# A change to a kernel

A Trainium2 kernel in raw Bass. Each change is traced through the code before it is run; then its result is given, and at the end why.

## The inputs

From the reference program:

~~~python
kernel_name = 'mk_adaln_d1_jaxref_r8_7e6d00'
_drawn_inputs = setup_inputs
def setup_inputs(seed: int=0):
    np.random.seed(seed)
    _w = jnp.asarray
    def _L0_attn_setup():
        import jax, jax.numpy as jnp
        import numpy as np
        B, S, D = (8, 256, 128)
        EPS = 1e-07
        def _loc_weights(steps):
            idx = jnp.arange(steps)
            location = jnp.abs(idx[None, :] - idx[:, None]).astype(jnp.float32)
            lw = 1.0 / (location + EPS) * (location != 0).astype(jnp.float32)
            return lw
        key = jax.random.key(seed)
        kx, kw = jax.random.split(key)
        x = jax.random.normal(kx, (B, S, D), dtype=jnp.float32)
        limit = float(np.sqrt(6.0 / (D + D)))
        W = jax.random.uniform(kw, (D, D), dtype=jnp.float32, minval=-limit, maxval=limit)
        b = jnp.zeros((D,), dtype=jnp.float32)
        return {'x': x, 'W': W, 'b': b}
    _L0_attn_in = _L0_attn_setup()
    def _L0_ffn_setup():
        import jax, jax.numpy as jnp
        import numpy as np
        D_MODEL, D_FF, N_EXPERTS, TOP_K = (128, 512, 8, 2)
        BATCH, SEQ = (2, 256)
        key = jax.random.key(seed)
        ks = jax.random.split(key, 10)
        s = 0.02
        return {'x': jax.random.normal(ks[0], (BATCH, SEQ, D_MODEL), jnp.float32), 'Wg': jax.random.normal(ks[1], (D_MODEL, N_EXPERTS), jnp.float32) * s, 'W1': jax.random.normal(ks[2], (N_EXPERTS, D_MODEL, D_FF), jnp.float32) * s, 'b1': jnp.zeros((N_EXPERTS, D_FF), jnp.float32), 'W2': jax.random.normal(ks[3], (N_EXPERTS, D_FF, D_MODEL), jnp.float32) * s, 'b2': jnp.zeros((N_EXPERTS, D_MODEL), jnp.float32), 'Ws1': jax.random.normal(ks[4], (D_MODEL, D_FF), jnp.float32) * s, 'bs1': jnp.zeros((D_FF,), jnp.float32), 'Ws2': jax.random.normal(ks[5], (D_FF, D_MODEL), jnp.float32) * s, 'bs2': jnp.zeros((D_MODEL,), jnp.float32)}
    _L0_ffn_in = _L0_ffn_setup()
    _L0_c = _w((lambda *s: np.random.randn(*s).astype(np.float32) * 0.05)(8, 128))
    _L0_wmod = _w((lambda *s: np.random.randn(*s).astype(np.float32) * 0.05)(128, 6 * 128) * 128 ** (-0.5))
    _d = {'L0_attn_x': _L0_attn_in['x'], 'L0_attn_W': _L0_attn_in['W'], 'L0_attn_b': _L0_attn_in['b'], 'L0_ffn_Wg': _L0_ffn_in['Wg'], 'L0_ffn_W1': _L0_ffn_in['W1'], 'L0_ffn_b1': _L0_ffn_in['b1'], 'L0_ffn_W2': _L0_ffn_in['W2'], 'L0_ffn_b2': _L0_ffn_in['b2'], 'L0_ffn_Ws1': _L0_ffn_in['Ws1'], 'L0_ffn_bs1': _L0_ffn_in['bs1'], 'L0_ffn_Ws2': _L0_ffn_in['Ws2'], 'L0_ffn_bs2': _L0_ffn_in['bs2'], 'L0_c': _L0_c, 'L0_wmod': _L0_wmod}
    _x0 = _d['L0_attn_x']
    _d['L0_attn_x'] = jax.random.normal(jax.random.fold_in(jax.random.key(seed), 1), (8, 1024, 128), dtype=_x0.dtype)
    del _x0
    return _d
def setup_inputs(seed=0):
    import zlib
    import numpy as np
    out = dict(_drawn_inputs(seed))
    spreads = {'L0_attn_b': (0.0, 0.8),
     'L0_ffn_b1': (0.0, 0.8),
     'L0_ffn_b2': (0.0, 0.462),
     'L0_ffn_bs1': (0.0, 0.8),
     'L0_ffn_bs2': (0.0, 0.336)}
    factors = {'L0_attn_W': 8.0,
     'L0_ffn_Wg': 2.872,
     'L0_ffn_W1': 5.207,
     'L0_ffn_W2': 4.073,
     'L0_ffn_Ws1': 3.706,
     'L0_ffn_Ws2': 2.849}
    for name, (base, spread) in spreads.items():
        noise = np.random.default_rng([zlib.crc32(name.encode()), seed]).standard_normal(out[name].shape)
        drawn = base * np.exp(spread * noise) if base else spread * noise
        out[name] = jnp.asarray(drawn.astype(out[name].dtype))
    for name, factor in factors.items():
        out[name] = (out[name] * factor).astype(out[name].dtype)
    return out
~~~

## The kernel

This version passes the check below. Parts that the changes do not touch are left out, as marked.

~~~python
from contextlib import ExitStack
import numpy as np
import concourse.bass as bass
from concourse import mybir
F32 = mybir.dt.float32
F32R = mybir.dt.float32r
I32 = mybir.dt.int32
U32 = mybir.dt.uint32
ALU = mybir.AluOpType
ACT = mybir.ActivationFunctionType
AX = mybir.AxisListType
P = 128
B, S, D = 8, 1024, 128
G = S // P
T = B * S
E, F = 8, 512
C = F // P
TILE = 512
SMALL = 256
K = TILE // P
REGION = T + SMALL
ROW = D + 2
# ... lines 23 to 25 left out
SPARE = E * REGION
X_ROWS = SPARE + SMALL
# ... lines 28 to 32 left out
EPS_ATT = 1e-7
# ... lines 34 to 53 left out
class Chain:
    def __init__(self, eng, sem, start):
        self.eng, self.sem, self.start, self.n = eng, sem, start, 0
    def __call__(self, ins, wait=True):
        ins.then_inc(self.sem, 1)
        self.n += 1
        if wait:
            self.eng.wait_ge(self.sem, self.now())
    def now(self):
        return self.start + self.n
def adaln_moe(nc, x, c_t, wmod, w_att, b_att, wg, packs, out):
    with ExitStack() as ctx:
        def sb(name, shape, dt=F32):
            return ctx.enter_context(nc.sbuf_tensor(name, shape, dt))
        def ps(name, shape):
            return ctx.enter_context(nc.psum_tensor(name, shape, F32))
        def sem(name):
            return ctx.enter_context(nc.semaphore(name))
        rows_x = nc.dram_tensor("rows_x", [X_ROWS, ROW], F32).ap()
# ... lines 73 to 75 left out
        before = sb("before", [P, P])
# ... lines 77 to 92 left out
        mod = sb("mod", [P, B, 5, D])
# ... lines 94 to 105 left out
        xhat, xhat2 = (rows_all[:, i * S:(i + 1) * S].rearrange("p (g d) -> p g d", g=G) for i in range(2))
        h2_ts = rows_all[:, 2 * S:3 * S]
        row_2 = rows_all[:, 3 * S:3 * S + G * ROW].rearrange("p (g r) -> p g r", g=G)
        w_exp = [w_ring[:, i * PACK:(i + 1) * PACK] for i in range(RING)]
        w_exp += [rows_all[:, i * PACK:(i + 1) * PACK] for i in range(CYCLE - RING)]
        half_sign = xhat2
# ... lines 112 to 121 left out
        row_1 = sb("row_1", [P, G, ROW])
        last_1 = work[:, 4 * S:4 * S + G * ROW].rearrange("p (g r) -> p g r", g=G)
        last_2 = work[:, 4 * S + G * ROW:4 * S + 2 * G * ROW].rearrange("p (g r) -> p g r", g=G)
        logits = sb("logits", [P, G, E])
        top_v = sb("top_v", [P, G, E])
        top_i = sb("top_i", [P, G, E], U32)
        top_f = sb("top_f", [P, G, E])
# ... lines 129 to 140 stand in the diff
        w_first = sb("w_first", [P, G])
        w_second = sb("w_second", [P, G])
        count = sb("count", [P, E])
        rest = sb("rest", [P, E])
        count_i = sb("count_i", [P, E], I32)
        tiles_i = sb("tiles_i", [P, E], I32)
# ... lines 147 to 152 left out
        table_e = sb("table_e", [P, LARGE_TILES, 2], I32)
        table_r = sb("table_r", [P, LARGE_TILES, 2], I32)
        pad_at = sb("pad_at", [P, E], I32)
        small_at = RING * K * ROW
# ... lines 157 to 162 stand in the diff
            tile_x.append(small_rows[i].rearrange("p (k r) -> p k r", r=ROW))
        tags = [sb(f"tags{i}", [P, rows_of(i) // P, 2]) for i in range(CYCLE)]
# ... lines 165 to 213 left out
        score_used = sem("score_used")
        tanh_done = sem("tanh_done")
        exp_done = sem("exp_done")
        prob_ready = sem("prob_ready")
# ... lines 218 to 227 left out
        ln2_h = sem("ln2_h")
        second_rows = sem("second_rows")
        last_second = sem("last_second")
# ... lines 231 to 235 left out
        route_step = sem("route_step")
        chosen_ready = sem("chosen_ready")
        gap_ready = sem("gap_ready")
        gap_exp = sem("gap_exp")
        rank_ps_ready = sem("rank_ps_ready")
        rank_used = sem("rank_used")
        carried = sem("carried")
        slots_ready = sem("slots_ready")
        scattered = sem("scattered")
        total_ps_ready = sem("total_ps_ready")
        table_step = sem("table_step")
        counted = sem("counted")
        table_ready = sem("table_ready")
        padded = sem("padded")
# ... lines 250 to 271 left out
        front_stored = sem("front_stored")
        stored = sem("stored")
# ... lines 274 to 280 stand in the diff
        block = ctx.enter_context(nc.Block())
        def wait(eng, on, count):
            if not isinstance(count, int) or count > 0:
                eng.wait_ge(on, count)
        def exists(b):
            return not isinstance(b, int) or 0 <= b < B
# ... lines 287 to 289 left out
        def wait_alone(eng, *waits):
            for on, v in waits:
                if not isinstance(v, int) or v > 0:
                    eng.wait_ge(on, v)
                    eng.sem_inc(places_passed, 1)
        @block.sync
        def _(sp):
            for b in range(B):
                sp.dma_start(res[:, b * G:(b + 1) * G, :].rearrange("p g d -> p (g d)"), x_v[:, b, :]).then_inc(x_in[min(b, 2)], 16)
            sp.dma_start(w_shared[:, :], packs[E]).then_inc(shared_loaded, 16)
            def load_weights(j, pos):
                e = sp.value_load(table_e[0:1, :, :].rearrange("p m o -> p (m o)")[:, bass.ds(j, 1)], min_val=0, max_val=E - 1)
                sp.dma_start(w_exp[pos][:, :], packs[bass.ds(e, 1), :, :].rearrange("e p n -> (e p) n")).then_inc(w_loaded[pos], 16)
            def load_rows(j, pos):
                n = rows_of(pos)
                r = sp.value_load(table_r[0:1, :, :].rearrange("p m o -> p (m o)")[:, bass.ds(j, 1)], min_val=0, max_val=X_ROWS - n)
                sp.dma_start(tile_x[pos][:, :, :].rearrange("p k r -> p (k r)"),
                             rows_x[bass.ds(r, n), :].rearrange("(p k) r -> p (k r)", p=P)).then_inc(x_loaded[pos], 16)
            sp.wait_ge(const_ready, 1)
            sp.dma_start(rows_x[SPARE:X_ROWS, :].rearrange("(p k) r -> p (k r)", p=P),
                         pad_rows[:, :, :].rearrange("p k r -> p (k r)")).then_inc(padded, 16)
            sp.wait_ge(counted, 1)
            for e in range(E):
                at = sp.value_load(pad_at[0:1, e:e + 1], min_val=0, max_val=SPARE - SMALL)
                sp.dma_start(rows_x[bass.ds(at, SMALL), :].rearrange("(p k) r -> p (k r)", p=P),
                             pad_rows[:, :, :].rearrange("p k r -> p (k r)")).then_inc(padded, 16)
            sp.wait_ge(table_ready, 1)
            for pos in range(RING):
                load_weights(pos, pos)
            sp.wait_ge(padded, 16 * (E + 1))
            sp.wait_ge(scattered, 16 * 2 * G * B)
            sp.wait_ge(h2t_kept, B)
            for pos in range(RING):
                load_rows(pos, pos)
            for pos in range(RING, CYCLE):
                load_weights(pos, pos)
                load_rows(pos, pos)
            def load(i, pos):
                j = CYCLE * i + pos
                wait_alone(sp, (xt_ps_ready, j - CYCLE + 1), (tagged, j - CYCLE + 1))
                load_rows(j, pos)
                wait_alone(sp, (y_evac, FRONT + j - CYCLE + 1))
                load_weights(j, pos)
            with sp.Fori(1, CYCLES - 1) as i:
# ... lines 334 to 337 left out
            for par in range(RING):
                sp.wait_ge(y_sent[par], sent_in_all(par))
            def load_results(b, half):
                for k in range(2):
                    sp.dma_start(z_half[half][k], z_v[k, bass.ds(b, 1), :, half * TILE:(half + 1) * TILE]
                                 .rearrange("b p n -> (b p) n")).then_inc(z_loaded[half], 16)
            def store(b, half):
                sp.wait_ge(results_added, 2 * b + half + 1 - FRONT)
                sp.wait_ge(fin_ready, 2 * b + half + 1 - FRONT)
                sp.dma_start(out_v[bass.ds(b, 1), :, half * TILE:(half + 1) * TILE].rearrange("b p n -> (b p) n"),
                             res[:, bass.ds(b * G + K * half, K), :].rearrange("p g d -> p (g d)")).then_inc(stored, 16)
# ... lines 349 to 356 left out
            sp.wait_ge(stored, 16 * (SHARED_TILES - FRONT))
        @block.gpsimd
        def _(pool):
# ... lines 360 to 380 left out
            step(nc.gpsimd.memset(h_ones[:, :, :, D:D + 1], 1.0), wait=False)
            pool.wait_ge(const_step, step.now())
# ... lines 383 to 389 stand in the diff
                                allow_small_or_imprecise_dtypes=True), wait=False)
            step(nc.gpsimd.iota(region_at[:, :], pattern=[[REGION, E]], base=0, channel_multiplier=0,
# ... lines 392 to 394 left out
            step(nc.gpsimd.iota(pad_rows[:, :, D:D + 1].bitcast(I32), pattern=[[0, SMALL // P]], base=NOWHERE, channel_multiplier=0))
            nc.gpsimd.tensor_copy(carry[0:1, :], region_at[0:1, :]).then_inc(const_ready, 1)
            def modulation(b0, b1, start):
                pool.wait_ge(mod_evac, 2 * b1)
                step = Chain(pool, mod_step, start)
                for at in (0, 2):
                    shift_, scale = (mod[:, b0:b1, at + i, :] for i in range(2))
                    gate = att_gate[:, b0:b1, :] if at == 0 else mod[:, b0:b1, 4, :]
                    sz = half_sign[:, b0:b1, :]
                    step(nc.gpsimd.tensor_scalar(scale, scale, 1.0, None, ALU.add), wait=False)
# ... lines 405 to 408 left out
                    if at == 0:
                        step(nc.gpsimd.tensor_tensor(scale, scale, gate, ALU.mult), wait=False)
                        step(nc.gpsimd.tensor_tensor(shift_, shift_, gate, ALU.mult))
                return start + step.n
            def gate_rows(b, par):
# ... lines 414 to 416 left out
                scale = mod[:, bass.ds(b, 1), 1, :].to_broadcast([P, G, D])
                shift_ = mod[:, bass.ds(b, 1), 0, :].to_broadcast([P, G, D])
                nc.gpsimd.tensor_tensor(h, xhat[:, :, :], scale, ALU.mult).then_inc(gate_step, 1)
                pool.wait_ge(gate_step, b + 1)
                nc.gpsimd.tensor_tensor(h, h, shift_, ALU.add).then_inc(gated, 1)
# ... lines 422 to 424 left out
                pool.wait_ge(ln2_pool_step, b + 1)
                nc.gpsimd.tensor_tensor(rstd2[:, :], rstd2[:, :], minus_half[:, 0:G], ALU.pow).then_inc(ln2_rstd, 1)
# ... lines 427 to 487 stand in the diff
                for k in range(rows_of(pos) // P):
                    nc.gpsimd.indirect_dma_start(rows_z[:, :], bass.IndirectOffsetOnAxis(ap=tags[pos][:, k, 0:1].bitcast(I32), axis=0),
# ... lines 490 to 498 left out
            def load_front(b, par):
                for k in range(2):
                    nc.gpsimd.dma_start(z_front[par][k], z_v[k, bass.ds(b, 1), :, :].rearrange("b p n -> (b p) n")).then_inc(front_loaded[par], 16)
            def combine_front(b, i, par):
                pool.wait_ge(front_loaded[par], 32 * (i + 1))
                step = Chain(pool, front_step, 3 * b)
                gate = mod[:, bass.ds(b, 1), 4, :].to_broadcast([P, G, D])
# ... lines 506 to 510 left out
                wait_alone(pool, (front_step, step.now()))
# ... lines 512 to 523 left out
        def _(act):
# ... lines 525 to 530 left out
            nc.scalar.activation(silu[:, :], c_sb[:, :], ACT.Exp, scale=-1.0).then_inc(silu_exp, 1)
            act.wait_ge(distance_ready, 1)
            nc.scalar.activation(lw[:, :], lw_mask[:, :], ACT.Abs).then_inc(distance_abs, 1)
            def modulation(n0, n1):
                for n in range(n0, n1):
                    act.wait_ge(mod_ps_ready, n + 1)
                    if n % 2 == 0:
                        nc.scalar.activation(att_gate[:, n // 2, :], value[:, n % 3, 2 * D:3 * D], ACT.Copy)
                        nc.scalar.activation(mod[:, n // 2, 0:2, :].rearrange("p m d -> p (m d)"),
                                             value[:, n % 3, 0:2 * D], ACT.Copy).then_inc(mod_evac, 1)
                    else:
                        nc.scalar.activation(mod[:, n // 2, 2:5, :].rearrange("p m d -> p (m d)"),
                                             value[:, n % 3, 0:3 * D], ACT.Copy).then_inc(mod_evac, 1)
            def normalise(b):
# ... lines 545 to 547 left out
                for g in range(G):
                    at = b * G + g
                    ins = nc.scalar.activation(xhat[:, g, :], res[:, bass.ds(at, 1), :].rearrange("p o d -> p (o d)"), ACT.Identity,
                                               scale=rstd[:, bass.ds(at, 1)], bias=shift[:, bass.ds(at, 1)])
                ins.then_inc(ln1_xhat, 1)
            def transposed(b, par, half, bank=misc[:, :]):
                wait_alone(act, (ht_ps_ready, 2 * b + half + 1))
                at = slice(half * 512, half * 512 + 512)
                nc.scalar.activation(h_f[half], bank, ACT.Identity,
                                     scale=mod_col[:, 2, bass.ds(b, 1)], bias=mod_col[:, 0, bass.ds(b, 1)]).then_inc(ht_ready, 1)
                act.wait_ge(ht_ready, 2 * b + half + 1)
                nc.scalar.activation(h_hi[par][:, at], h_f[half], ACT.Copy).then_inc(h_hi_ready, 1)
# ... lines 560 to 563 left out
            def weights(b, t):
                act.wait_ge(score_used, G * b + t + 1)
                nc.scalar.activation(prob[:, t % 4, :], prob[:, t % 4, :], ACT.Tanh).then_inc(tanh_done, 1)
                act.wait_ge(tanh_done, G * b + t + 1)
# ... lines 568 to 574 stand in the diff
                wait_alone(act, (h2t_ps_ready, 2 * b + half + 1))
                nc.scalar.activation(h2_ts[:, half * 512:half * 512 + 512], bank, ACT.Identity,
                                     scale=mod_col[:, 3, bass.ds(b, 1)], bias=mod_col[:, 1, bass.ds(b, 1)]).then_inc(h2t_staged, 1)
            def keep_h2t(b):
                wait_alone(act, (h2t_staged, 2 * b + 2))
                nc.scalar.activation(h2_t[:, bass.ds(b * S, S)], h2_ts[:, :], ACT.Copy).then_inc(h2t_kept, 1)
# ... lines 581 to 583 left out
            def batch(b, par):
                if exists(b + 1) and not (isinstance(b, int) and b == 0):
                    transposed(b + 1, 1 - par, 0)
                weights(b, 0)
                if isinstance(b, int) and b == 0:
# ... lines 589 to 624 left out
            nc.scalar.activation(watt_hi[:, :], watt_sb[:, :], ACT.Copy).then_inc(watt_hi_ready, 1)
# ... lines 626 to 630 left out
            def split_x(n, par, src):
                wait(act, up_ready, C * (n - 1))
                rows = src.shape[-1]
                nc.scalar.activation(xt_hi[par][:, 0:rows], src, ACT.Copy).then_inc(x_hi_ready, 1)
            def split_w(par, w):
                nc.scalar.activation(w1_hi[par], w[:, 0:F], ACT.Copy).then_inc(w_hi_ready, 1)
# ... lines 637 to 641 left out
            def shared_rows(n):
                return h2_t[:, n * TILE:(n + 1) * TILE]
            act.wait_ge(shared_loaded, 16)
            split_w(0, w_shared)
            split_x(0, 0, shared_rows(0))
            act.wait_ge(score_ready, G * B)
            split_x(1, 1, shared_rows(1))
            gap_exponent(B - 2)
            act.wait_ge(value_step, G * B)
            relu(0, w_shared, 0)
# ... lines 652 to 662 stand in the diff
            keep_h2t(B - 1)
            for n in range(4, FRONT):
                if 5 < n + 1 < FRONT:
                    split_x(n + 1, (n + 1) % 2, shared_rows(n + 1))
# ... lines 667 to 671 left out
            def expert_x(i, pos):
                act.wait_ge(xt_ps_ready, CYCLE * i + pos + 1)
                split_x(FRONT + CYCLE * i + pos, pos % 2, xt_ps[:, 0:rows_of(pos)])
# ... lines 675 to 692 left out
            def split_rows(n, par, tile):
                wait_alone(act, (up_ready, C * (n - 1)))
                nc.scalar.activation(xt_hi[par], h2_t[:, bass.ds(tile * TILE, TILE)], ACT.Copy).then_inc(x_hi_ready, 1)
            def shared(b, half, last=False):
                n = ROW_TILES + 2 * b + half
                relu(n, w_shared, half)
                if not last:
                    split_rows(n + 2, (ROW_TILES + half) % 2, 2 * b + half + 2)
# ... lines 701 to 712 left out
        def _(dve):
            def moments_of(b, st, mom, chain, done, rows):
                step = Chain(dve, chain, b)
                wait_alone(dve, rows, (done, b))
                for g in range(G):
                    ins = nc.vector.bn_stats(st[:, g, :], res[:, bass.ds(b * G + g, 1), :].rearrange("p o d -> p (o d)"))
                step(ins, wait=False)
                wait_alone(dve, (step.sem, step.now()))
                for g in range(G):
                    ins = nc.vector.bn_aggr(mom[:, g, :], st[:, g, :])
                ins.then_inc(done, 1)
# ... lines 724 to 738 left out
            nc.vector.tensor_copy(silu_b[:, :, :], silu[:, :].rearrange("p (b o) -> p b o", o=1).to_broadcast([P, B, P])).then_inc(silu_ready, 1)
# ... lines 740 to 747 left out
            def location_weights(t):
                at = slice((G - 1 - t) * P, (G - t) * P)
                lw_chain(nc.vector.reciprocal(lw[:, at], lw[:, at]))
                lw_chain(nc.vector.scalar_tensor_tensor(out=lw[:, at], in0=lw_mask[:, at], scalar=0.0, in1=lw[:, at], op0=ALU.not_equal, op1=ALU.mult))
            def split_h(b, par, half):
                at = slice(half * 512, half * 512 + 512)
                dve.wait_ge(h_hi_ready, 2 * b + half + 1)
                nc.vector.tensor_tensor(h_lo[par][:, at], h_f[half], h_hi[par][:, at].bitcast(F32), ALU.subtract).then_inc(h_split, 1)
            def split_q(b, par, half, bank=misc[:, :]):
                at = slice(half * 512, half * 512 + 512)
# ... lines 758 to 769 left out
            at = slice((G - 1) * P, (G - 1) * P + S)
# ... lines 771 to 774 left out
            def normalise_2(b, to=xhat2):
                dve.wait_ge(ln2_rstd, b + 1)
                if to is xhat2:
                    wait(dve, ln2_h, b)
                for g in range(G):
                    ins = nc.vector.tensor_scalar(to[:, g, :], res[:, bass.ds(b * G + g, 1), :].rearrange("p o d -> p (o d)"),
                                                  moments2[:, g, 0:1], rstd2[:, g:g + 1], ALU.subtract, ALU.mult)
                ins.then_inc(ln2_xhat, 1)
            def weigh(b, t):
# ... lines 784 to 787 left out
                at = (G - 1 - t) * P
                nc.vector.tensor_tensor(prob[:, t % 4, :].rearrange("p (h n) -> p h n", h=2), score[:, 2 * (t % 2):2 * (t % 2) + 2, :],
                                        lw[:, at:at + S].rearrange("p (h n) -> p h n", h=2), ALU.mult).then_inc(score_used, 1)
            def clear_diagonal(b, t):
                dve.wait_ge(exp_done, G * b + t + 1)
                own = prob[:, t % 4, t * P:(t + 1) * P]
                nc.vector.tensor_tensor(own, own, offdiag[:, :], ALU.mult).then_inc(prob_ready, 1)
            def attend(b):
                dve.wait_ge(value_step, G * b + G)
                step = Chain(dve, att_step, b)
                for i in range(3):
                    n = min(3, G - 3 * i)
                    col = value[:, i, 0:n * (D + 1)].rearrange("p (s d) -> p s d", d=D + 1)[:, :, D]
                    ins = nc.vector.tensor_scalar(den[:, 3 * i:3 * i + n], col, EPS_ATT, None, ALU.add)
                step(ins)
                nc.vector.reciprocal(rden[:, :], den[:, :]).then_inc(rden_ready, 1)
                dve.wait_ge(rden_ready, b + 1)
                for s in range(G):
                    r = res[:, bass.ds(b * G + s, 1), :].rearrange("p o d -> p (o d)")
                    ins = nc.vector.scalar_tensor_tensor(out=r, in0=value_at(s), scalar=rden[:, s:s + 1], in1=r, op0=ALU.mult, op1=ALU.add)
                ins.then_inc(value_used, 1)
            def choose(b):
                dve.wait_ge(logits_ps_ready, b + 1)
                step = Chain(dve, route_step, ROUTE * b)
                nc.vector.tensor_copy(logits[:, :, :].rearrange("p g e -> p (g e)"), misc[:, 0:G * E]).then_inc(logits_ready, 1)
                wait_alone(dve, (logits_ready, b + 1))
                for g in range(G):
                    ins = nc.vector.max(top_v[:, g, :], logits[:, g, :])
                step(ins, wait=False)
                wait_alone(dve, (step.sem, step.now()))
                for g in range(G):
# ... lines 819 to 833 stand in the diff
            def take_ranks(b):
                dve.wait_ge(rank_ps_ready, b + 1)
# ... lines 836 to 843 stand in the diff
                step(nc.vector.tensor_tensor(hot_1[:, :, :], hot_1[:, :, :], place[:, :, :], ALU.mult), wait=False)
                step(nc.vector.tensor_tensor(hot_2[:, :, :], hot_2[:, :, :], place[:, :, :], ALU.mult))
                step(nc.vector.tensor_reduce(slot_f[:, 0, :], hot_1[:, :, :], AX.X, ALU.add), wait=False)
                step(nc.vector.tensor_reduce(slot_f[:, 1, :], hot_2[:, :, :], AX.X, ALU.add))
                dve.wait_ge(gap_exp, b + 1)
                step(nc.vector.tensor_scalar(gap_1[:, :], gap_e[:, :], 1.0, None, ALU.add))
# ... lines 850 to 856 stand in the diff
                step(nc.vector.tensor_scalar(other_rows[:, :, D].bitcast(I32), token_no[:, :], float(T), None, ALU.add))
                nc.vector.tensor_scalar(token_no[:, :], token_no[:, :], float(S), None, ALU.add).then_inc(slots_ready, 1)
                dve.wait_ge(slots_ready, b + 1)
                assert CHOOSE + step.n == ROUTE, step.n
            def split_x(n, par, src):
                dve.wait_ge(x_hi_ready, n + 1)
                rows = src.shape[-1]
                nc.vector.tensor_tensor(xt_lo[par][:, 0:rows], src, xt_hi[par][:, 0:rows].bitcast(F32), ALU.subtract).then_inc(x_split, 1)
            def split_w(m, par, w):
                dve.wait_ge(w_hi_ready, m + 1)
# ... lines 867 to 899 stand in the diff
                weigh(b, 5)
# ... lines 901 to 931 stand in the diff
                dve.wait_ge(ln2_xhat, B)
                dve.wait_ge(h2t_ps_ready, 2 * B)
                dve.wait_ge(score_ready, G * B)
                step = Chain(dve, last_step, 0)
                scale = mod[:, B - 1:B, 3, :].to_broadcast([P, G, D])
                shift_ = mod[:, B - 1:B, 2, :].to_broadcast([P, G, D])
                dve.wait_ge(ln2_h, B - 1)
                step(nc.vector.tensor_tensor(xhat[:, :, :], xhat[:, :, :], scale, ALU.mult))
                nc.vector.tensor_tensor(last_1[:, :, 0:D], xhat[:, :, :], shift_, ALU.add).then_inc(ln2_h, 1)
                nc.vector.tensor_tensor(last_2[:, :, 0:D], xhat[:, :, :], shift_, ALU.add).then_inc(last_second, 1)
            batches(dve, batch)
            def shared(n):
                par, half = n % 2, n % 2
                dve.wait_ge(down_ready, n + 1)
                step = Chain(dve, y_step, 2 * n)
                bias = w_shared[:, B2_AT:PACK].rearrange("p (o d) -> p o d", o=1).to_broadcast([P, K, D])
                step(nc.vector.tensor_tensor(tile_y[par][:, :, :], yacc[par].rearrange("p (k d) -> p k d", k=K), bias, ALU.add))
                gate = mod[:, n // 2:n // 2 + 1, 4, :].to_broadcast([P, K, D])
# ... lines 950 to 967 stand in the diff
            shared(2)
            dve.wait_ge(total_ps_ready, 1)
# ... lines 970 to 976 stand in the diff
            def tiles_up_to(kind, rows, size, rounding):
                step(nc.vector.tensor_scalar(count_i[:, :], rows[:, :], float(rounding), None, ALU.add))
                step(nc.vector.tensor_scalar(tiles_i[:, :], count_i[:, :], size.bit_length() - 1, None, ALU.arith_shift_right))
                sum_of = [sums[:, kind, i, :] for i in range(4)]
                step(nc.vector.tensor_copy(sum_of[0][:, own], tiles_i[:, :]))
                for i in range(3):
                    by = slice(E // 2 - 2 ** i, E // 2 + E - 2 ** i)
                    step(nc.vector.tensor_tensor(sum_of[i + 1][:, own], sum_of[i][:, own], sum_of[i][:, by], ALU.add))
                return sum_of[3]
            def fill_table(kind, ends, size, limit):
# ... lines 987 to 989 left out
                ends_b = ends[:, own].rearrange("p (o e) -> p o e", o=1).to_broadcast([P, LARGE_TILES, E])
                step_b = row_step[:, :].rearrange("p (o e) -> p o e", o=1).to_broadcast([P, LARGE_TILES, E])
# ... lines 992 to 1000 left out
            step(nc.vector.tensor_scalar(ends[:, own], ends[:, own], float(LARGE_TILES), None, ALU.min), wait=False)
# ... lines 1002 to 1036 left out
            def weigh_expert(i, pos):
# ... lines 1038 to 1040 left out
                for k in range(groups):
                    ins = nc.vector.tensor_scalar(tile_y[par][:, k, :], tile_y[par][:, k, :], tags[pos][:, k, 1:2], None, ALU.mult)
                ins.then_inc(y_ready, 1)
# ... lines 1044 to 1069 left out
            def evacuate(b, half):
# ... lines 1071 to 1076 left out
                wait(dve, results_added, 2 * b + half + 1 - FRONT if not isinstance(b, int) or 2 * b + half > FRONT else 0)
# ... lines 1078 to 1115 left out
        def _(pe):
            pe.wait_ge(cond_loaded, 32)
            pe.wait_ge(silu_ready, 1)
            for i, m in enumerate((0, 3, 1, 4)):
                ins = nc.tensor.matmul(misc[:, i * B:(i + 1) * B], wmod_sb[:, m * D:(m + 1) * D], silu[:, :], start=True, stop=True)
            ins.then_inc(col_ps_ready, 1)
# ... lines 1122 to 1129 left out
            def misc_rows(src, half, bank=misc):
                for k in range(4):
                    ins = nc.tensor.transpose(bank[:, k * P:(k + 1) * P], src[:, 4 * half + k, :], ident[:, :])
# ... lines 1133 to 1145 left out
            def queries(b, par, half, bank=misc):
# ... lines 1147 to 1149 left out
                at = slice(half * 512, half * 512 + 512)
                product(bank[:, :], (watt_hi[:, :], watt_lo[:, :]), (h_hi[par][:, at], h_lo[par][:, at])).then_inc(qt_ps_ready, 1)
            def scores(b, par, t):
                if t == 0:
                    pe.wait_ge(qt_ready, 2 * b + 2)
                wait(pe, score_used, G * b + t - 1)
                keys = slice(t * P, (t + 1) * P)
                for half in range(2):
                    at = slice(half * 512, half * 512 + 512)
                    ins = product(score[:, 2 * (t % 2) + half, :], (h_hi[par][:, keys], h_lo[par][:, keys]), (q_hi[par][:, at], q_lo[par][:, at]))
                ins.then_inc(score_ready, 1)
            def values(b, par, t):
                pe.wait_ge(prob_ready, G * b + t + 1)
# ... lines 1163 to 1165 left out
                for s in range(G):
                    c0 = (s % 3) * (D + 1)
                    ins = nc.tensor.matmul(value[:, s // 3, c0:c0 + D + 1], prob[:, t % 4, s * P:(s + 1) * P], h_ones[:, par, t, :],
                                           start=(t == 0 and s % 3 == 0), stop=(t == G - 1), skip_group_check=True)
                ins.then_inc(value_step, 1)
# ... lines 1171 to 1175 left out
            def gate_logits(b):
                pe.wait_ge(h2t_staged, 2 * b + 2)
                for g in range(G):
                    ins = nc.tensor.matmul(misc[:, g * E:(g + 1) * E], h2_ts[:, g * P:(g + 1) * P], wg_sb[:, :], start=True, stop=True)
                ins.then_inc(logits_ps_ready, 1)
# ... lines 1181 to 1243 left out
            def up(n, m, x_par, w_par, rows=TILE, first=False):
                pe.wait_ge(w_split, m + 1)
                pe.wait_ge(x_split, n + 1)
                for c in range(C):
                    if not first:
                        pe.wait_ge(hidden_ready, C * (n - 1) + c + 1)
                    at = slice(c * P, (c + 1) * P)
                    product(score[:, c, 0:rows], (w1_hi[w_par][:, at], w1_lo[w_par][:, at]),
                            (xt_hi[x_par][:, 0:rows], xt_lo[x_par][:, 0:rows])).then_inc(up_ready, 1)
            def down(n, w, par, rows=TILE, first=False):
                if not first:
                    pe.wait_ge(y_evac, n - 1)
                for c in range(C):
                    pe.wait_ge(hidden_ready, C * n + c + 1)
                    for k in range(rows // P):
                        ins = nc.tensor.matmul(yacc[par][:, k * D:(k + 1) * D], hidden[par][:, c, k * P:(k + 1) * P],
                                               w[:, W2_AT + c * D:W2_AT + (c + 1) * D],
                                               start=(c == 0 and k == 0), stop=(c == C - 1), skip_group_check=True)
                ins.then_inc(down_ready, 1)
            pe.wait_ge(h2t_kept, FRONT // 2)
            pe.wait_ge(shared_loaded, 16)
            pe.wait_ge(score_used, G * B)
            def shared_up(n):
                up(n, 0, n % 2, 0, first=(n == 0))
            def shared_down(n):
                down(n, w_shared, n % 2, first=(n < 2))
            shared_up(0)
            shared_up(1)
            ranks(B - 2)
# ... lines 1273 to 1282 stand in the diff
            ranks(B - 1)
            shared_up(4)
# ... lines 1285 to 1288 left out
            shared_up(5)
            for n in range(6, FRONT):
                shared_up(n)
                shared_down(n - 1)
            pe.wait_ge(counted, 1)
            def transpose_rows(i, pos, first=False):
# ... lines 1295 to 1297 left out
                for k in range(rows_of(pos) // P):
                    ins = nc.tensor.transpose(xt_ps[:, k * P:(k + 1) * P], tile_x[pos][:, k, 0:D], ident[:, :])
                ins.then_inc(xt_ps_ready, 1)
# ... lines 1301 to 1358 left out
~~~

## The check

Each version is built for the chip and then run in the instruction-level simulator with its race detector on. The run must end, and the outputs must be finite and agree with the reference within bounds. A version can fail by a data race, a semaphore race, a deadlock, NaN or inf, wrong values, a read of memory that it has not written, or a refusal by the build. The simulator fills memory that was never written with NaN and refuses most reads of bytes that still belong to an earlier tile.

## Change 1, to the kernel above

~~~diff
--- before.py
+++ after.py
@@ -129,12 +129,12 @@
         hot_1 = sb("hot_1", [P, G, E])
         hot_2 = sb("hot_2", [P, G, E])
         chosen = sb("chosen", [P, G, E])
-        earlier = sb("earlier", [P, G + 1, E])
+        prefix = [sb(f"prefix{i}", [P, G // 2 + G, E]) for i in range(3)]
+        earlier = prefix[2][:, G // 2 - 1:G // 2 + G, :]
         carry = sb("carry", [P, E])
         place = sb("place", [P, G, E])
         slot_f = sb("slot_f", [P, 2, G])
-        slot = sb("slot", [P, 2, G], I32)
-        last_slot = sb("last_slot", [P, 2, G], I32)
+        slot = [sb(f"slot{i}", [P, 2, G], I32) for i in range(2)]
         gap = sb("gap", [P, G])
         gap_e = sb("gap_e", [P, G])
         gap_1 = sb("gap_1", [P, G])
@@ -157,6 +157,7 @@
         row_1_flat = row_1[:, :, :].rearrange("p g r -> p (g r)")
         small_rows = [lw[:, small_at:small_at + SMALL // P * ROW]]
         small_rows += [row_1_flat[:, i * SMALL // P * ROW:(i + 1) * SMALL // P * ROW] for i in range(2)]
+        rows_1, rows_2 = (row_1, last_1), (row_2, last_2)
         tile_x = []
         for i in range(RING):
             tile_x.append(lw[:, i * K * ROW:(i + 1) * K * ROW].rearrange("p (k r) -> p k r", r=ROW))
@@ -274,7 +275,7 @@
         x_v = x.rearrange("(b p g) d -> p b (g d)", b=B, p=P, g=G)
         out_v = out.rearrange("(b p g) d -> b p (g d)", b=B, p=P, g=G)
         z_v = rows_z.rearrange("(k b p g) d -> k b p (g d)", k=2, b=B, p=P, g=G)
-        ROUTE, CHOOSE = 25, 13
+        ROUTE, CHOOSE = 20, 8
         z_half = [[hidden[2][:, 2 * i + k, :] for k in range(2)] for i in range(2)]
         z_front = [[xhat[:, :, :].rearrange("p g d -> p (g d)"), xhat2[:, :, :].rearrange("p g d -> p (g d)")],
                    [r[:, :, :].rearrange("p g r -> p (g r)")[:, 0:G * D] for r in (row_1, row_2)]]
@@ -383,7 +384,8 @@
             rstd_1(0, 1)
             step(nc.gpsimd.memset(carry[:, :], 0.0), wait=False)
             step(nc.gpsimd.memset(sums[:, :, :, :], 0.0), wait=False)
-            step(nc.gpsimd.memset(earlier[:, 0, :], 0.0), wait=False)
+            for sums_of in prefix:
+                step(nc.gpsimd.memset(sums_of[:, 0:G // 2, :], 0.0), wait=False)
             step(nc.gpsimd.iota(expert_no[:, :, :], pattern=[[0, G], [1, E]], base=0, channel_multiplier=0,
                                 allow_small_or_imprecise_dtypes=True), wait=False)
             step(nc.gpsimd.iota(token_no[:, :], pattern=[[1, G]], base=0, channel_multiplier=G,
@@ -427,61 +429,63 @@
             def expert_rows(b):
                 pool.wait_ge(ln2_xhat, b + 1)
                 pool.wait_ge(h2t_ps_ready, 2 * b + 2)
-                wait(pool, scattered, 16 * 2 * G * b)
-                wait(pool, second_rows, b)
-                scale = mod[:, bass.ds(b, 1), 3, :].to_broadcast([P, G, D])
-                shift_ = mod[:, bass.ds(b, 1), 2, :].to_broadcast([P, G, D])
+                wait(pool, scattered, 16 * 2 * G * (b - 1))
+                wait(pool, second_rows, b - 1)
+                scale = mod[:, b:b + 1, 3, :].to_broadcast([P, G, D])
+                shift_ = mod[:, b:b + 1, 2, :].to_broadcast([P, G, D])
                 nc.gpsimd.tensor_tensor(xhat2[:, :, :], xhat2[:, :, :], scale, ALU.mult).then_inc(ln2_mod_step, 1)
                 pool.wait_ge(ln2_mod_step, b + 1)
-                nc.gpsimd.tensor_tensor(row_1[:, :, 0:D], xhat2[:, :, :], shift_, ALU.add).then_inc(ln2_h, 1)
-            def scatter(k, g0, g1, both_rows=(row_1, row_2), slot=slot):
-                for g in range(g0, g1):
-                    nc.gpsimd.indirect_dma_start(rows_x[:, :], bass.IndirectOffsetOnAxis(ap=slot[:, k, g:g + 1], axis=0),
-                                                 both_rows[k][:, g, :], None).then_inc(scattered, 16)
-            def scatter_first(b):
-                wait_alone(pool, (slots_ready, b + 1))
-                scatter(0, 0, G // 2)
-                pool.wait_ge(score_used, G * (b + 3))
-                scatter(0, G // 2, G)
-            def scatter_second(b, half):
-                if half == 0:
-                    wait_alone(pool, (second_rows, b + 1))
-                scatter(1, half * G // 2, (half + 1) * G // 2)
-            def scatter_all(b, both_rows, slot, second, copies):
-                wait_alone(pool, (slots_ready, b + 1))
-                scatter(0, 0, G, both_rows, slot)
-                wait_alone(pool, (second, copies))
-                scatter(1, 0, G, both_rows, slot)
+                nc.gpsimd.tensor_tensor(rows_1[b % 2][:, :, 0:D], xhat2[:, :, :], shift_, ALU.add).then_inc(ln2_h, 1)
+            def scatter(b, m):
+                k, g = m // G, m % G
+                nc.gpsimd.indirect_dma_start(rows_x[:, :], bass.IndirectOffsetOnAxis(ap=slot[b % 2][:, k, g:g + 1], axis=0),
+                                             (rows_1, rows_2)[k][b % 2][:, g, :], None).then_inc(scattered, 16)
+            def scatter_step(b, m, at):
+                pool.wait_ge(score_used, at + 1)
+                scatter(b, m)
+                if b % 2:
+                    pool.wait_ge(prob_ready, at)
+                scatter(b, m + 1)
+            LATE = 3
             def batch(b, par):
-                if exists(b - 3):
-                    scatter_second(b - 3, 0)
+                if exists(b - 2):
+                    expert_rows(b - 2)
                 if exists(b + 1):
                     gate_rows(b + 1, 1 - par)
-                if exists(b - 3):
-                    scatter_second(b - 3, 1)
-                if isinstance(b, int) and b == 0:
+                if b == 0:
                     rstd_1(2, 3)
                     modulation(2, B, done)
                     rstd_1(3, AHEAD)
-                if exists(b - 2):
-                    expert_rows(b - 2)
+                if exists(b - 3):
+                    for i in range(LATE):
+                        scatter_step(b - 3, 2 * (G - LATE + i), G * b + 1 + i)
                 if exists(b - 1):
                     rstd_2(b - 1)
-                if isinstance(b, int) and b == 1:
+                if b == 1:
                     rstd_1(AHEAD, B)
                 if exists(b - 2):
-                    scatter_first(b - 2)
+                    wait_alone(pool, (slots_ready, b - 1))
+                    for i in range(G - LATE):
+                        if 2 * i == G:
+                            wait_alone(pool, (second_rows, b - 1))
+                        scatter_step(b - 2, 2 * i, G * b + LATE + i)
             rstd_1(1, 2)
             done = modulation(0, 1, 0)
             gate_rows(0, 0)
             done = modulation(1, 2, done)
             batches(pool, batch)
-            scatter_second(B - 3, 0)
+            expert_rows(B - 2)
+            for i in range(LATE):
+                scatter(B - 3, 2 * (G - LATE + i))
+                scatter(B - 3, 2 * (G - LATE + i) + 1)
             rstd_2(B - 1)
-            scatter_second(B - 3, 1)
-            expert_rows(B - 2)
-            scatter_all(B - 2, (row_1, row_2), slot, second_rows, B - 1)
-            scatter_all(B - 1, (last_1, last_2), last_slot, last_second, 1)
+            for b, second, copies in ((B - 2, second_rows, B - 1), (B - 1, last_second, 1)):
+                wait_alone(pool, (slots_ready, b + 1))
+                for m in range(G):
+                    scatter(b, m)
+                wait_alone(pool, (second, copies))
+                for m in range(G, 2 * G):
+                    scatter(b, m)
             def send(i, pos):
                 par = pos % RING
                 wait_alone(pool, (y_ready, CYCLE * i + pos + 1))
@@ -568,7 +572,7 @@
                 nc.scalar.activation(prob[:, t % 4, :], prob[:, t % 4, :], ACT.Exp).then_inc(exp_done, 1)
             def second_copy(b):
                 act.wait_ge(ln2_h, b + 1)
-                nc.scalar.activation(row_2[:, :, 0:D], row_1[:, :, 0:D], ACT.Copy).then_inc(second_rows, 1)
+                nc.scalar.activation(rows_2[b % 2][:, :, 0:D], rows_1[b % 2][:, :, 0:D], ACT.Copy).then_inc(second_rows, 1)
             def stage_h2t(b, half, bank=misc[:, :]):
                 wait(act, logits_ps_ready, b)
                 wait(act, h2t_kept, b)
@@ -652,11 +656,11 @@
             split_x(2, 0, shared_rows(2))
             relu(1, w_shared, 1)
             split_x(3, 1, shared_rows(3))
+            second_copy(B - 2)
             stage_h2t(B - 1, 0)
             stage_h2t(B - 1, 1, xt_ps)
             relu(2, w_shared, 0)
             split_x(4, 0, shared_rows(4))
-            second_copy(B - 2)
             relu(3, w_shared, 1)
             split_x(5, 1, shared_rows(5))
             gap_exponent(B - 1)
@@ -819,15 +823,19 @@
                     ins = nc.vector.max_index(top_i[:, g, :], top_v[:, g, :], logits[:, g, :])
                 step(ins, wait=False)
                 nc.vector.tensor_tensor(gap[:, :], top_v[:, :, 1], top_v[:, :, 0], ALU.subtract).then_inc(gap_ready, 1)
-                dve.wait_ge(route_step, ROUTE * b + step.n)
+                return step
+            def count_chosen(b, step):
+                dve.wait_ge(route_step, step.now())
                 step(nc.vector.tensor_copy(top_f[:, :, :], top_i[:, :, :]))
                 step(nc.vector.tensor_tensor(hot_1[:, :, :], expert_no[:, :, :], top_f[:, :, 0:1].to_broadcast([P, G, E]), ALU.is_equal), wait=False)
                 step(nc.vector.tensor_tensor(hot_2[:, :, :], expert_no[:, :, :], top_f[:, :, 1:2].to_broadcast([P, G, E]), ALU.is_equal))
-                step(nc.vector.tensor_tensor(chosen[:, :, :], hot_1[:, :, :], hot_2[:, :, :], ALU.add))
+                own = slice(G // 2, G // 2 + G)
+                step(nc.vector.tensor_tensor(prefix[0][:, own, :], hot_1[:, :, :], hot_2[:, :, :], ALU.add))
                 wait(dve, rank_ps_ready, b)
-                for g in range(G):
-                    ins = nc.vector.tensor_tensor(earlier[:, g + 1, :], earlier[:, g, :], chosen[:, g, :], ALU.add)
-                    if g < G - 1:
+                for i in range(3):
+                    to, by = prefix[1 - i % 2] if i < 2 else prefix[2], slice(G // 2 - 2 ** i, G // 2 + G - 2 ** i)
+                    ins = nc.vector.tensor_tensor(to[:, own, :], prefix[i % 2][:, own, :], prefix[i % 2][:, by, :], ALU.add)
+                    if i < 2:
                         step(ins)
                 ins.then_inc(chosen_ready, 1)
                 assert step.n == CHOOSE, step.n
@@ -836,8 +844,8 @@
                 rank = misc[:, 0:E].rearrange("p (o e) -> p o e", o=1).to_broadcast([P, G, E])
                 nc.vector.tensor_tensor(place[:, :, :], earlier[:, 0:G, :], rank, ALU.add).then_inc(rank_used, 1)
                 nc.vector.tensor_tensor(carry[:, :], carry[:, :], earlier[:, G, :], ALU.add).then_inc(carried, 1)
-            def assign(b, both_rows=(row_1, row_2), slot=slot):
-                first_rows, other_rows = both_rows
+            def assign(b):
+                first_rows, other_rows = rows_1[b % 2], rows_2[b % 2]
                 step = Chain(dve, route_step, ROUTE * b + CHOOSE)
                 dve.wait_ge(rank_used, b + 1)
                 dve.wait_ge(carried, b + 1)
@@ -850,7 +858,7 @@
                 step(nc.vector.reciprocal(w_first[:, :], gap_1[:, :]))
                 step(nc.vector.tensor_tensor(w_second[:, :], w_first[:, :], gap_e[:, :], ALU.mult))
                 dve.wait_ge(ln2_h, b + 1)
-                step(nc.vector.tensor_copy(slot[:, :, :], slot_f[:, :, :]), wait=False)
+                step(nc.vector.tensor_copy(slot[b % 2][:, :, :], slot_f[:, :, :]), wait=False)
                 step(nc.vector.tensor_copy(first_rows[:, :, D + 1], w_first[:, :]), wait=False)
                 step(nc.vector.tensor_copy(other_rows[:, :, D + 1], w_second[:, :]), wait=False)
                 step(nc.vector.tensor_copy(first_rows[:, :, D].bitcast(I32), token_no[:, :]), wait=False)
@@ -867,33 +875,37 @@
                 nc.vector.tensor_tensor(w1_lo[par], w[:, 0:F], w1_hi[par].bitcast(F32), ALU.subtract).then_inc(w_split, 1)
             def batch(b, par):
                 weigh(b, 0)
-                if isinstance(b, int) and b == 0:
+                if exists(b - 2):
+                    count_chosen(b - 2, route_chain[b - 2])
+                if b == 0:
                     moments_1(2)
-                if isinstance(b, int) and b == 1:
+                if b == 1:
                     moments_1(AHEAD)
                 weigh(b, 1)
-                if exists(b - 2):
-                    take_ranks(b - 2)
                 if exists(b - 1):
                     attend(b - 1)
                 clear_diagonal(b, 0)
+                if exists(b - 2):
+                    take_ranks(b - 2)
                 weigh(b, 2)
                 if exists(b + 1):
                     split_h(b + 1, 1 - par, 0)
+                clear_diagonal(b, 1)
                 weigh(b, 3)
-                clear_diagonal(b, 1)
                 if exists(b + 1):
                     split_h(b + 1, 1 - par, 1)
                 if exists(b - 1):
                     moments_2(b - 1)
                 if exists(b + 1):
                     split_q(b + 1, 1 - par, 0)
-                if isinstance(b, int) and b == 0:
+                if b == 0:
                     moments_1(3)
-                if isinstance(b, int) and b == 1:
+                if b == 1:
                     moments_1(AHEAD + 1)
                 clear_diagonal(b, 2)
                 weigh(b, 4)
+                if exists(b - 2):
+                    assign(b - 2)
                 if exists(b + 1):
                     split_q(b + 1, 1 - par, 1)
                 clear_diagonal(b, 3)
@@ -901,31 +913,28 @@
                 clear_diagonal(b, 4)
                 if exists(b - 1):
                     normalise_2(b - 1)
-                if isinstance(b, int) and b == 0:
+                if b == 0:
                     moments_1(4)
-                if isinstance(b, int) and b == 1:
+                if b == 1:
                     moments_1(AHEAD + 2)
-                if exists(b - 2):
-                    assign(b - 2)
-                if isinstance(b, int) and b == 0:
+                if b == 0:
                     shift_1(2, 3)
-                if isinstance(b, int) and b == 1:
+                if b == 1:
                     shift_1(3, AHEAD)
                 weigh(b, 6)
                 clear_diagonal(b, 5)
                 weigh(b, 7)
                 clear_diagonal(b, 6)
-                if isinstance(b, int) and b == 1:
+                if b == 1:
                     shift_1(AHEAD, B)
+                clear_diagonal(b, G - 1)
                 if not exists(b + 1):
-                    clear_diagonal(b, G - 1)
                     split_w(0, 0, w_shared)
                     split_x(0, 0, shared_rows(0))
                     split_x(1, 1, shared_rows(1))
                 if exists(b - 1):
-                    choose(b - 1)
-                if exists(b + 1):
-                    clear_diagonal(b, G - 1)
+                    route_chain[b - 1] = choose(b - 1)
+            route_chain = {}
             def shared_rows(n):
                 return h2_t[:, n * TILE:(n + 1) * TILE]
             def last_rows():
@@ -950,18 +959,19 @@
                 step(nc.vector.tensor_tensor(tile_y[par][:, :, :], tile_y[par][:, :, :], gate, ALU.mult))
                 r = res[:, (n // 2) * G + K * half:(n // 2) * G + K * half + K, :]
                 nc.vector.tensor_tensor(r, r, tile_y[par][:, :, :], ALU.add).then_inc(y_evac, 1)
+            count_chosen(B - 2, route_chain[B - 2])
             attend(B - 1)
             take_ranks(B - 2)
             moments_2(B - 1)
-            split_x(2, 0, shared_rows(2))
-            shared(0)
+            assign(B - 2)
             dve.wait_ge(gated, B)
             dve.wait_ge(ht_ps_ready, 2 * B)
             normalise_2(B - 1, xhat)
+            split_x(2, 0, shared_rows(2))
+            shared(0)
             split_x(3, 1, shared_rows(3))
-            assign(B - 2)
             last_rows()
-            choose(B - 1)
+            count_chosen(B - 1, choose(B - 1))
             split_x(4, 0, shared_rows(4))
             shared(1)
             take_ranks(B - 1)
@@ -970,7 +980,7 @@
             step = Chain(dve, table_step, 0)
             step(nc.vector.tensor_tensor(count[:, :], misc[:, 0:E], region_at[:, :], ALU.subtract))
             nc.vector.tensor_tensor(pad_at[:, :], count[:, :], region_at[:, :], ALU.add).then_inc(counted, 1)
-            assign(B - 1, (last_1, last_2), last_slot)
+            assign(B - 1)
             split_x(5, 1, shared_rows(5))
             shared(3)
             own, before_ = slice(E // 2, E // 2 + E), slice(E // 2 - 1, E // 2 + E - 1)
@@ -1273,10 +1283,10 @@
             pe.wait_ge(value_used, B)
             shared_down(0)
             shared_down(1)
-            shared_up(2)
             pe.wait_ge(rank_used, B - 1)
             transpose_h2(B - 1, 0, misc, xhat)
             transpose_h2(B - 1, 1, xt_ps, xhat)
+            shared_up(2)
             gate_logits(B - 1)
             shared_up(3)
             shared_down(2)
~~~

### Trace

1. Diff by hunk.
- `earlier` becomes rows 3..11 of `prefix[2]`; three `prefix` buffers have 12 rows each. `slot` becomes two buffers and `last_slot` goes.
- `rows_1, rows_2 = (row_1, last_1), (row_2, last_2)`: batches alternate between `row_*` and the `work` views.
- `ROUTE, CHOOSE = 20, 8`.
- Pool zeroes rows 0..3 of every `prefix`.
- Pool: `expert_rows` waits for one batch less on `scattered` and `second_rows`. Scatters are paced by `score_used` and `prob_ready`, and the batch and tail are reordered.
- ACT: `second_copy` uses parity rows, and `second_copy(B - 2)` moves before `stage_h2t(B - 1, ...)`.
- DVE: `choose` is split, with `count_chosen` in the next batch. `take_ranks` and `assign` move, and the tail is reordered.
- PE: `shared_up(2)` follows the last `transpose_h2`.

2. Prefix arithmetic. `own` is rows 4..11. For i=0, `prefix[0]` rows 4..11 plus 3..10 go to `prefix[1]`. For i=1, `prefix[1]` plus rows 2..9 go to `prefix[0]`. For i=2, `prefix[0]` plus rows 0..7 go to `prefix[2]`. The conditional expression binds tighter than the comma, so `to` is one buffer. Shifts 1, 2 and 4 over eight groups give an inclusive sum. Row 3 is zero, so `earlier[:, 0:G]` is the exclusive sum and `earlier[:, G]` the total. Rows 0..3 are zeroed by the memsets, before the constants are signalled. The values agree with the old loop.

3. Do the constants match? `choose` makes steps 1 and 2. `count_chosen` makes `top_f` 3, `hot_1` 4, `hot_2` 5, `prefix[0]` 6, and i=0,1 give 7 and 8. `CHOOSE` is 8. The old body was 13 with ROUTE 25, leaving 12 for `assign`; 8+12=20. The same `Chain` object carries its count from `choose` to `count_chosen`. In batch b, `assign(b - 2)` ends at ROUTE*(b-1), where `choose(b - 1)` starts. No other `route_step` producer falls between.

4. Can reusing `prefix[0]` overtake a reader? The i=2 add reads it. The next batch's write comes after `take_ranks`, which waits on `rank_ps_ready`, itself reached through PE's use of `chosen_ready`, and after `assign`, which waits on `rank_used`. The `wait(dve, rank_ps_ready, b)` stands before the prefix adds and before `prefix[2]` is overwritten. The PE operand lines of `ranks` are left out, so whether it still names `earlier` cannot be read.

5. Does the pacing deadlock? Take b=4. Pool runs `expert_rows(2)` and `gate_rows(5)`, then `scatter_step(1, 10, 33)`, which wants `score_used` 34 and `prob_ready` 33. These are `weigh(4, 1)` and `clear_diagonal(4, 0)`. The third wants 36 and 35: `weigh(4, 3)` and `clear_diagonal(4, 2)`. DVE reaches those without `rstd_2(3)`. Then `rstd_2(3)` runs and Pool waits for `slots_ready` 3 from `assign(2)`, which needs `ln2_h` 3, already given. The last paced scatter asks for `score_used` 40. `normalise_2(3)` needs only the `rstd_2(3)` issued earlier. On the printed lines no cycle appears; ACT's batch body is left out.

6. Which scatters does `expert_rows` need finished? It writes `rows_1[b % 2]`, whose previous readers are the scatters of batch b-2. The removed wait demanded `16 * 2 * G * b`; the new one demands `16 * 2 * G * (b - 1)`. Each batch issues 16 scatters, 256 in all. In DVE/Pool batch 2, batch 0 issues 5 pairs: m=0..9. In batch 3, batch 0 issues its late six, m=10..15, and then batch 1 issues m=0..9.

7. Batch 4 opens with `expert_rows(2)`. Issued so far is 256 from batch 0 plus 160 from batch 1, or 416. The wait is `scattered >= 256`. The old wait always equalled everything issued, so it was exact. Is the new one met only by batch 0's scatters? The Trainium skill's DMA page says that two DMAs through the same engine are not ordered, and that with two DMAs in flight on one semaphore, a later one's increments can fill the count of an earlier one. For example, batch 0's m=15 unfinished on one of its 16 engines and one early engine completion of a batch 1 scatter give 15*16 + 15 + 1 = 256.

8. Does another wait close it? Between `scatter(0, 15)` and `expert_rows(2)`, Pool waits on `score_used`, `prob_ready`, `slots_ready`, `second_rows`, `ln2_xhat` and `h2t_ps_ready`. All come from compute engines and none is an increment of a scatter. SP waits on `scattered` only for the full `16 * 2 * G * B`. So `tensor_tensor(rows_1[0][:, :, 0:D], ...)` can write `row_1` while a batch-0 scatter still reads it. ACT's `second_copy(2)` into `rows_2[0]` and DVE's write of `slot[0]` rest on the same count through `ln2_h`. It recurs for batches 3 to 6: the count wanted is 256*(b-1), with 160 extra in flight.

9. Do the neighbours use one count this way? `front_loaded[par]`, `y_sent[par]` and `x_loaded[pos]` are split per slot, and `padded` is waited at its full total. `scattered` is now the partially waited DMA count with a later set already in flight.

10. `rows_1[1]` is `last_1`, in `work` at column 4*S onward. It used to be written only in the tail, after `dve.wait_ge(score_ready, G * B)`. That wait suggests memory used by the scores. Batch 1 now writes it in batch 3, while scores run. The layout lines of `work` are left out, so an overlap cannot be settled, but it adds risk of a data race.

11. Tail. `count_chosen(B - 2)` precedes `take_ranks(B - 2)`, and PE calls `ranks(B - 2)` after `shared_up(1)`, which needs only the splits done in the last batch. `normalise_2(B - 1, xhat)` precedes `transpose_h2`, and `shared_up(2)` waits for the later `split_x(2)`. `assign(B - 2)` needs `gap_exponent(B - 2)`, which ACT does before `relu(0)`. No cycle shows there.

12. Weighing. The arithmetic and counts hold. The partial wait on `scattered` can be met by increments of either batch, on every run's structure, from `expert_rows(2)` on. Its consequence is an unordered overwrite of `row_1`, but the fault is the ambiguous wait itself. The unseen overlap of `last_1` ranks second because the printed lines do not prove it. The forecast is a semaphore race at the `scattered` wait.

Verdict before the run: it fails with a semaphore race (chance of passing: 19 in 100).

### Result

The version failed with a semaphore race.

~~~text
SemaphoreRace: Pool (I-1142) waits for semaphore $169 scattered >= 256, which can be met by Pool (I-1025) (incremented it to 16), Pool (I-1028) (incremented it to 32), Pool (I-1032) (incremented it to 48), Pool (I-1035) (incremented it to 64), Pool (I-1039) (incremented it to 80), Pool (I-1042) (incremented it to 96), Pool (I-1046) (incremented it to 112), Pool (I-1049) (incremented it to 128), Pool (I-1055) (incremented it to 144), Pool (I-1058) (incremented it to 160), Pool (I-1072) (incremented it to 176), Pool (I-1075) (incremented it to 192), Pool (I-1079) (incremented it to 208), Pool (I-1082) (incremented it to 224), Pool (I-1086) (incremented it to 240), Pool (I-1089) (incremented it to 256) and also by Pool (I-1072) (incremented it to 176), Pool (I-1075) (incremented it to 192), Pool (I-1079) (incremented it to 208), Pool (I-1082) (incremented it to 224), Pool (I-1086) (incremen
~~~

## Trying a fix

Step 7 found it: Pool's `scattered >= 256` in `expert_rows(2)` also counts batch 1's increments, from I-1072 on; the message is cut. A semaphore per parity cures it. `last_rows` shares the slip: it overwrites `last_1` and `last_2` without waiting for batch 5's scatters, so it needs that wait.

~~~diff
--- before.py
+++ after.py
@@ -243,5 +243,5 @@
         carried = sem("carried")
         slots_ready = sem("slots_ready")
-        scattered = sem("scattered")
+        scattered = [sem(f"scattered{i}") for i in range(2)]
         total_ps_ready = sem("total_ps_ready")
         table_step = sem("table_step")
@@ -319,5 +319,6 @@
                 load_weights(pos, pos)
             sp.wait_ge(padded, 16 * (E + 1))
-            sp.wait_ge(scattered, 16 * 2 * G * B)
+            for par in range(2):
+                sp.wait_ge(scattered[par], 16 * 2 * G * (B // 2))
             sp.wait_ge(h2t_kept, B)
             for pos in range(RING):
@@ -430,5 +431,5 @@
                 pool.wait_ge(ln2_xhat, b + 1)
                 pool.wait_ge(h2t_ps_ready, 2 * b + 2)
-                wait(pool, scattered, 16 * 2 * G * (b - 1))
+                wait(pool, scattered[b % 2], 16 * 2 * G * (b // 2))
                 wait(pool, second_rows, b - 1)
                 scale = mod[:, b:b + 1, 3, :].to_broadcast([P, G, D])
@@ -440,5 +441,5 @@
                 k, g = m // G, m % G
                 nc.gpsimd.indirect_dma_start(rows_x[:, :], bass.IndirectOffsetOnAxis(ap=slot[b % 2][:, k, g:g + 1], axis=0),
-                                             (rows_1, rows_2)[k][b % 2][:, g, :], None).then_inc(scattered, 16)
+                                             (rows_1, rows_2)[k][b % 2][:, g, :], None).then_inc(scattered[b % 2], 16)
             def scatter_step(b, m, at):
                 pool.wait_ge(score_used, at + 1)
@@ -946,4 +947,5 @@
                 shift_ = mod[:, B - 1:B, 2, :].to_broadcast([P, G, D])
                 dve.wait_ge(ln2_h, B - 1)
+                dve.wait_ge(scattered[1], 16 * 2 * G * (B // 2 - 1))
                 step(nc.vector.tensor_tensor(xhat[:, :, :], xhat[:, :, :], scale, ALU.mult))
                 nc.vector.tensor_tensor(last_1[:, :, 0:D], xhat[:, :, :], shift_, ALU.add).then_inc(ln2_h, 1)
~~~

Each partial wait now equals every increment issued on its semaphore, and the next ones are ordered after it. Pool issues batch 5's last scatters before `rstd_2(B - 1)`, so DVE's wait for 768 closes no printed cycle. A left-out use of `scattered` would break the build. The larger risk is `last_1` in `work`: the old wait for all scores suggests an overlap that the first fault may have hidden. Chance of passing: 60 in 100.

The patched version passed the check.

The run confirms the patch as a whole, in the simulator and not on a chip. It cures the fault and keeps the change's one-batch overlap. No run tested the `last_rows` wait alone; it holds DVE until batch 5's scatters land.

"Batch 1's increments, from I-1072 on" is false: I-1072 is the eleventh scatter, batch 0's m = 10. The forecast's overlap in `work` guessed at left-out lines; the run showed no race there.

## Why change 1 failed

The rule is in the message and on the Trainium skill's DMA page: two DMAs in flight on one semaphore can fill each other's count. The old kernel had the same single semaphore, but its wait, `16 * 2 * G * b`, equalled everything issued, and that protected `row_1`, `row_2` and `slot`.

A chip could be harmed too: nothing orders the scatter's read before the overwrite, so wrong rows could be sent. How often was not run.

The trace in hindsight. The forecast was right. Steps 6 to 8 decided it, and their 256, 160 and 416 recount correctly.

Step 11 is false where it says `shared_up(1)` "needs only the splits done in the last batch": `up` with n = 1 also waits for `hidden_ready` 1 to 4, from relu 0.

Step 5 is false where it says `normalise_2(3)` "needs only the `rstd_2(3)` issued earlier": it also waits for `ln2_h` 3, which `expert_rows(2)` gives at the head of Pool's batch, so no cycle follows. Step 8's list of Pool's waits leaves out `ln2_pool_step`, which likely belongs to `rstd_2(2)`; no scatter increments it either, so its conclusion stands.

Step 11 also passed over `last_rows`, whose writes to `last_1` and `last_2` had no wait for batch 5's scatters.

Step 10 rested on the left-out layout of `work`. The patched version keeps `last_1` in use for batch 1, and the simulator accepted it. Steps 4 and 5 left the lines of `ranks` and ACT's batch body open; the run of the patched version shows no fault there.

To carry over. When double buffering relaxes a wait on a DMA semaphore by one batch, compare the count waited for with everything already issued on that semaphore; if more is in flight and nothing orders those increments after the counted ones, give each buffer its own semaphore or wait for everything issued. Then check every other writer of the newly shared buffer, the tail's included, for a wait on the last readers.
